# Splitting the initialisation of the node accumulator across the first pipeline turns of the scalar engine

A Trainium2 kernel in raw Bass, reviewed for correctness before it was run.

## The reference

~~~python
import numpy as np
import jax
import jax.numpy as jnp
def _softmax(x, axis=-1):
    return jax.nn.softmax(x, axis=axis)
def _gelu(x):
    return jax.nn.gelu(x, approximate=True)
def _silu(x):
    return jax.nn.silu(x)
def _sigmoid(x):
    return jax.nn.sigmoid(x)
def _layernorm(x, axis=-1, eps=1e-05):
    m = jnp.mean(x, axis=axis, keepdims=True)
    v = jnp.var(x, axis=axis, keepdims=True)
    return (x - m) / jnp.sqrt(v + eps)
def _scatter_add(tgt, idx, src, axis=0):
    return tgt.at[idx].add(src)
def _segment_sum(src, seg, n):
    return jax.ops.segment_sum(src, seg, n)
kernel_name = 'mk_gnn_resnorm_d2_gnn_r32_5aec2d'
def setup_inputs(seed: int=0):
    np.random.seed(seed)
    _w = jnp.asarray
    def _rec_inputs():
        import jax
        import jax.numpy as jnp
        _gk = jax.random.key(seed)
        x = -0.0005121 + 1.001 * jax.random.normal(jax.random.fold_in(_gk, 1), (50000, 64), jnp.float32)
        src = jax.random.randint(jax.random.fold_in(_gk, 2), (50000,), 0, 50000, jnp.int32)
        dst = jnp.minimum((50000 * jax.random.uniform(jax.random.fold_in(_gk, 3), (50000,)) ** 2.0).astype(jnp.int32), 49999)
        _o = jnp.argsort(dst, stable=True)
        src = src[_o]
        dst = dst[_o]
        edge_attr_64 = -9.77346e-05 + 0.999888 * jax.random.normal(jax.random.fold_in(_gk, 12), (50000, 64), jnp.float32)
        edge_weight = jax.random.uniform(jax.random.fold_in(_gk, 14), (50000,), jnp.float32, 0.0, 0.999999)
        return (x, src, dst, edge_attr_64, edge_weight)
    x, src, dst, edge_attr_64, edge_weight = _rec_inputs()
    def _L0_gnn_setup():
        import jax, jax.numpy as jnp
        import numpy as np
        N = 50000
        E = 25000
        D = 64
        key = jax.random.key(seed)
        k1, k2, k3, k4, k5, k6 = jax.random.split(key, 6)
        node_feats = jax.random.normal(k1, (N, D), dtype=jnp.float32)
        edge_feats = jax.random.normal(k2, (E, D), dtype=jnp.float32)
        src = jax.random.randint(k3, (E,), 0, N, dtype=jnp.int32)
        dst = jnp.sort(jax.random.randint(k4, (E,), 0, N, dtype=jnp.int32))
        lim = 1.0 / np.sqrt(D)
        W = jax.random.uniform(k5, (D, D), minval=-lim, maxval=lim, dtype=jnp.float32)
        b = jax.random.uniform(k6, (D,), minval=-lim, maxval=lim, dtype=jnp.float32)
        return {'node_feats': node_feats, 'edge_feats': edge_feats, 'src': src, 'dst': dst, 'W': W, 'b': b}
    _L0_gnn_all = _L0_gnn_setup()
    _L0_gnn_in = {k: v for k, v in _L0_gnn_all.items() if k in ('W', 'b')}
    del _L0_gnn_all
    def _L1_gnn_setup():
        import jax, jax.numpy as jnp
        import numpy as np
        N_NODES = 3125
        N_EDGES = 50000
        D_IN = 64
        D_OUT = 64
        key = jax.random.key(seed)
        k1, k2, k3, k4, k5 = jax.random.split(key, 5)
        x = jax.random.normal(k1, (N_NODES, D_IN), dtype=jnp.float32)
        edge_index = jax.random.randint(k2, (2, N_EDGES), 0, N_NODES, dtype=jnp.int64)
        edge_weight = jax.random.uniform(k3, (N_EDGES,), dtype=jnp.float32)
        W = jax.random.normal(k4, (D_OUT, D_IN), dtype=jnp.float32) / np.sqrt(D_IN)
        bias = jnp.zeros((D_OUT,), dtype=jnp.float32)
        prelu_w = jnp.array(0.25, dtype=jnp.float32)
        return {'x': x, 'edge_index': edge_index, 'edge_weight': edge_weight, 'W': W, 'bias': bias, 'prelu_w': prelu_w}
    _L1_gnn_all = _L1_gnn_setup()
    _L1_gnn_in = {k: v for k, v in _L1_gnn_all.items() if k in ('W', 'bias', 'prelu_w')}
    del _L1_gnn_all
    return {'x': x, 'src': src, 'dst': dst, 'edge_attr_64': edge_attr_64, 'edge_weight': edge_weight, 'L0_gnn_W': _L0_gnn_in['W'], 'L0_gnn_b': _L0_gnn_in['b'], 'L1_gnn_W': _L1_gnn_in['W'], 'L1_gnn_bias': _L1_gnn_in['bias'], 'L1_gnn_prelu_w': _L1_gnn_in['prelu_w']}
def reference(x, src, dst, edge_attr_64, edge_weight, L0_gnn_W, L0_gnn_b, L1_gnn_W, L1_gnn_bias, L1_gnn_prelu_w):
    import jax
    import jax.numpy as jnp
    def _L0_gnn_ref(node_feats, edge_feats, src, dst, W, b):
        import jax, jax.numpy as jnp
        import numpy as np
        N = 50000
        E = 25000
        D = 64
        m = node_feats[src] + edge_feats
        seg_max = jax.ops.segment_max(m, dst, num_segments=N)
        seg_max = jnp.where(jnp.isfinite(seg_max), seg_max, 0.0)
        ex = jnp.exp(m - seg_max[dst])
        denom = jax.ops.segment_sum(ex, dst, num_segments=N)
        a = ex / jnp.maximum(denom[dst], 1e-38)
        agg = jax.ops.segment_sum(m * a, dst, num_segments=N)
        out = jax.nn.relu(agg @ W.T + b) + node_feats
        return out
    def _L1_gnn_ref(x, edge_index, edge_weight, W, bias, prelu_w):
        import jax, jax.numpy as jnp
        import numpy as np
        N_NODES = 3125
        N_EDGES = 50000
        D_IN = 64
        D_OUT = 64
        N = x.shape[0]
        loop = jnp.arange(N, dtype=edge_index.dtype)
        src = jnp.concatenate([edge_index[0], loop])
        dst = jnp.concatenate([edge_index[1], loop])
        ew = jnp.concatenate([edge_weight, jnp.ones((N,), dtype=edge_weight.dtype)])
        deg = jax.ops.segment_sum(ew, dst, num_segments=N)
        dinv = jnp.where(deg > 0, jax.lax.rsqrt(jnp.maximum(deg, 1e-12)), 0.0)
        norm = dinv[src] * ew * dinv[dst]
        h = x @ W.T
        msg = h[src] * norm[:, None]
        out = jax.ops.segment_sum(msg, dst, num_segments=N) + bias
        return jnp.where(out > 0, out, prelu_w * out)
    edge_index = jnp.stack([src, dst])
    x = _layernorm(x + _L0_gnn_ref(x, edge_attr_64, src, dst, L0_gnn_W, L0_gnn_b), axis=-1)
    x = _layernorm(x + _L1_gnn_ref(x, edge_index, edge_weight, L1_gnn_W, L1_gnn_bias, L1_gnn_prelu_w), axis=-1)
    return x
_drawn_inputs = setup_inputs
def setup_inputs(seed=0):
    import zlib
    import numpy as np
    out = dict(_drawn_inputs(seed))
    spreads = {'L1_gnn_bias': (0.0, 0.1)}
    factors = {}
    for name, (base, spread) in spreads.items():
        noise = np.random.default_rng([zlib.crc32(name.encode()), seed]).standard_normal(out[name].shape)
        drawn = base * np.exp(spread * noise) if base else spread * noise
        out[name] = jnp.asarray(drawn.astype(out[name].dtype))
    for name, factor in factors.items():
        out[name] = (out[name] * factor).astype(out[name].dtype)
    return out
~~~

## The kernel before

This version passed the check below.

Parts that the change does not touch are left out, as marked.

~~~python
import concourse.bass as bass
from concourse import mybir
import numpy as np
from contextlib import ExitStack
F32 = mybir.dt.float32
BF16 = mybir.dt.bfloat16
I32 = mybir.dt.int32
ALU = mybir.AluOpType
ACT = mybir.ActivationFunctionType
AX_X = mybir.AxisListType.X
N = 50000
E = 50000
D = 64
P = 128
BLK = 256
Q = 4
WIN = Q * P
NB = -(-E // BLK)
NW = -(-N // WIN)
HALF_BLOCKS = NB // 2
HALF = HALF_BLOCKS * BLK
COLS = 2 * BLK
CHUNKS = HALF_BLOCKS // 2
SETS = 2 * (-(-(NB + NW) // 8))
EARLY = CHUNKS - 5
STEPS = 4 * SETS
R = D + 1
PAD_NODE = NW * WIN - 1
TAIL_E = E - (NB - 1) * BLK
TAIL_N = N - (NW - 1) * WIN
NODES = NW * Q
BATCH = NODES // CHUNKS
WB = BATCH // Q
BIG = 1.0e38
EPS = 1e-5
def constants():
    p = np.arange(P)
    ident = np.eye(P)
    node_of = np.zeros((P, Q, P))
    node_of[:] = (Q * p[None, :] + np.arange(Q)[:, None])[None] - WIN // 2
    shift = np.zeros((P, P))
    shift[p[:64], p[:64] + 64] = 1.0
    kept = np.concatenate([ident, shift], 1)
    i = np.arange(HALF_BLOCKS)
    order = np.stack([4 * (i // 2) + i % 2, 4 * (i // 2) + 2 + i % 2])
    setup = np.zeros((P, STEPS + 4 * HALF_BLOCKS + 2 * NB + 2 + WIN))
    setup[:, :STEPS] = np.arange(STEPS)
    at = STEPS
    for h_from in range(2):
        for h_to in range(2):
            before = order[h_from][:, None] < order[h_to][None, :]
            setup[:HALF_BLOCKS, at:at + HALF_BLOCKS] = before
            at += HALF_BLOCKS
    for h in range(2):
        setup[i, at + order[h]] = 1.0
        at += NB
    for h in range(2):
        setup[:HALF_BLOCKS, at + h] = order[h]
    setup[:, at + 2:] = node_of.reshape(P, -1)
    return kept.astype(np.float32), setup.astype(np.float32)
def gnn_kernel(nc, x, src, dst, ef, ew, w0t, b0, w1t, b1, slope, kept_d, setup_d, out, rows_d, x1_d, hs_d):
    ctx = ExitStack()
    with ctx:
        def sb(name, shape, dt=F32):
            return ctx.enter_context(nc.sbuf_tensor(name, shape, dt))
        def sem(name):
            return ctx.enter_context(nc.semaphore(name))
        acc_t = sb("acc", [P, NODES * R])
        acc = acc_t[:, :].rearrange("p (w q r) -> p w q r", q=Q, r=R)
        accn = acc_t[:, :].rearrange("p (n r) -> p n r", r=R)
        kept = sb("kept", [P, 256])
        ident = kept[:, 0:128]
        shift = kept[:, 128:256]
        nident = sb("nident", [P, P])
        node_of16 = sb("node_of16", [P, WIN], BF16)
        minus_starts = sb("minus_starts", [P, COLS], BF16)
# ... lines 77 to 88 left out
        w1 = sb("w1", [P, P])
        b0r = sb("b0r", [P, R])
        b1r = sb("b1r", [P, D])
        slo = sb("slo", [P, 1])
        dinv = sb("dinv", [P, NODES])
        cap = sb("cap", [P, CHUNKS, 3])
        fixs = sb("fixs", [P, 16])
# ... lines 96 to 99 left out
        WORK = 14420
        work = sb("work", [P, WORK])
        class Carve:
            def __init__(self, t, end):
                self.t, self.at, self.end = t, 0, end
            def take(self, cols, parts=P):
                self.at += cols
                assert self.at <= self.end
                return self.t[0:parts, self.at - cols:self.at]
        HB = HALF_BLOCKS
        cs = Carve(acc_t, NODES * R)
        setc = cs.take(STEPS + 4 * HB + 2 * NB + 2 + WIN)
        kf = setc[:, 0:STEPS]
# ... lines 113 to 159 left out
        rows_w = [ca.take(8 * R) for _ in range(2)]
        rows = [t.rearrange("p (n r) -> p n r", r=R) for t in rows_w]
        parts_w = [ca.take(8 * 3 * R // 2).bitcast(BF16) for _ in range(2)]
        parts = [t.rearrange("p (n s r) -> p n s r", s=3, r=R) for t in parts_w]
        cb = Carve(work, WORK)
        xin = [cb.take(8 * D) for _ in range(4)]
# ... lines 166 to 169 left out
        xdt = [cb.take(8 * D) for _ in range(2)]
        var, mean, rstd, rdin = [cb.take(NODES) for _ in range(4)]
        g3 = [cb.take(8 * D) for _ in range(4)]
        rows3_w = [cb.take(8 * R) for _ in range(2)]
# ... lines 174 to 177 left out
        bank = [ctx.enter_context(nc.psum_tensor(f"bank{i}", [P, 512], F32)) for i in range(8)]
        m_p, n_p, q_p = bank[0:2], bank[2], bank[3]
        h_p = bank[2:4]
        names = """passed pads nat_d nat_s nat_w flags_d misc_d consts_d weights_d dch src_ready ppe0 ppe1 ppe2 cst16 sources tables acc_init
        tr m_ready colmax max_ready z_ready relu_ready exp_ready sum_ready mex_ready den_ready rc_ln rc_ready q_ready w_ready
        captured fix_row fix_pe fix_q fix_a fix_store
        deg_max dinv_sqrt dinv_ready z1 z z_sum z_cen z_sq z_sum2 z_var z_std z_rstd  x1_t x1_tc hsp hs_out hs_acc x1m p3_clear
        o_sc o_b o_neg o_x o_z o_sum o_cen o_sq o_sum2 o_var o_std o_rstd o_out""".split()
        S = {n: sem("s_" + n) for n in names}
# ... lines 187 to 201 left out
        def first(c, ring=2):
            return isinstance(c, int) and c < ring
        def uses(u, ring=2):
            return -(-(CHUNKS - u) // ring)
        def staged(eng, *stages):
            stages = [(*st, CHUNKS)[:4] for st in stages]
            deep = max(lag for lag, _, _, _ in stages)
            assert all(lag + n >= CHUNKS // 4 * 4 for lag, _, _, n in stages)
            head = (deep + 7) // 4
            def turn(c, r, i):
                for lag, f, ring, n in stages:
                    if not isinstance(c, int) or 0 <= c - lag < n:
                        u = (r - lag) % ring
                        f(c - lag, u, (4 // ring) * i + (r - lag - u) // ring)
# ... lines 216 to 226 left out
        def add(eng, instr, p, k, ready, sums):
# ... lines 228 to 230 left out
            a = acc[:, bass.ds(w, 1), :, 0:cols].rearrange("p w q r -> p (w q) r")
            if not (isinstance(k, int) and k == 0):
                eng.wait_ge(p["added"], k)
            instr.tensor_tensor(a, a, sums[:, :, 0:cols], ALU.add).then_inc(p["added"], 1)
        def load_step(eng, p, k, n, v):
            if isinstance(k, int) and k == STEPS - 1:
                j = NB
            else:
# ... lines 239 to 264 left out
        LAST = (CHUNKS - 1) * WB * WIN
# ... lines 266 to 271 left out
        def _(sp):
# ... lines 273 to 295 left out
            sp.dma_start(fpi[0:HB, 1:2], dst.rearrange("(a n) -> a n", n=1)[HALF - 1:HALF + (HB - 1) * BLK:BLK, :], allow_slow_non_contiguous=True).then_inc(S["misc_d"], 16)
            sp.dma_start(n0i, dst[HALF - 1:HALF].rearrange("(a n) -> a n", a=1).broadcast_to([P, 1])).then_inc(S["misc_d"], 16)
            for t, d in ((w0, w0t), (w1, w1t)):
                for h in range(2):
                    sp.dma_start(t[h * D:(h + 1) * D, h * D:(h + 1) * D], d).then_inc(S["weights_d"], 16)
            sp.dma_start(b0r[:, 0:D], b0.rearrange("(a n) -> a n", a=1).broadcast_to([P, D])).then_inc(S["weights_d"], 16)
            sp.dma_start(b1r[:, :], b1.rearrange("(a n) -> a n", a=1).broadcast_to([P, D])).then_inc(S["weights_d"], 16)
            sp.dma_start(slo[:, :], slope.broadcast_to([P, 1])).then_inc(S["weights_d"], 16)
            def load_idx(c, u, table):
                sp.dma_start(idx_now[u][:, :], at(table[:, :], 8 * c, 8)).then_inc(s_idx[u], 16)
            def load_ef(c, u, i):
                if not first(c, 4):
                    sp.wait_ge(S["tr"], c - 3)
                for h in range(2):
                    d = g1[u].rearrange("p (n h f) -> p n h f", n=4, h=2)[:, :, h, :]
                    if isinstance(c, int) and c == CHUNKS - 1 and h == 1:
                        r0 = (NB - 2) * BLK
                        sp.dma_start(d[:, 0:2, :], ef[r0:r0 + BLK, :].rearrange("(n p) f -> p n f", p=P)).then_inc(s_ef[u], 16)
                        sp.dma_start(d[0:TAIL_E, 2:3, :].rearrange("p t f -> p (t f)"), ef[r0 + BLK:E, :]).then_inc(s_ef[u], 16)
                    else:
                        sp.dma_start(d, ef[bass.ds(c * COLS + h * HALF, COLS), :].rearrange("(n p) f -> p n f", p=P)).then_inc(s_ef[u], 16)
                if isinstance(c, int) and c == 0:
                    sp.wait_ge(S["sources"], 1)
                load_idx(c, u, idx)
# ... lines 320 to 332 left out
            def wait_tables(c, u, i):
                if isinstance(c, int) and c == 0:
                    sp.wait_ge(S["tables"], 1)
            staged(sp, (7, store_rows(ph[0], parts_w), 2), (0, load_ef, 4), (8, wait_tables, 2), (8, load_set(sp, ph[0]), 2, EARLY))
            sp.wait_ge(S["fix_row"], 1)
            sp.dma_start(rows_d[NB * P:(NB + 1) * P, :], fixrow[:, :, :, :].rearrange("p t s r -> p (t s r)")).then_inc(S["fix_store"], 16)
            late_sets(ph[0])
            def load_x(b, u, i):
                if not first(b, 4):
                    sp.wait_ge(S["z"], b - 3)
                tv = xin[u].rearrange("p (w f) -> p w f", w=WB)
                if isinstance(b, int) and b == CHUNKS - 1:
                    sp.dma_start(tv[:, 0:WB - 1, :], full_windows(x)).then_inc(s_xin[u], 16)
                    sp.dma_start(tv[0:TAIL_N // Q, WB - 1, :], short_window(x)).then_inc(s_xin[u], 16)
# ... lines 347 to 354 left out
            sp.wait_ge(ph[0]["added"], STEPS)
            staged(sp, (8, store_x1, 4), (11, store_h, 2), (0, load_x, 4))
            def next_idx(c, u, i):
                if not first(c, 4):
                    sp.wait_ge(ph[1]["hi"], c - 3)
                load_idx(c, u, idx_h)
            staged(sp, (5, store_rows(ph[1], parts3_w), 2), (0, next_idx, 4), (6, load_set(sp, ph[1]), 2, EARLY))
            late_sets(ph[1])
            for u in range(4):
# ... lines 364 to 369 left out
            def store_out(b, u, i):
                sp.wait_ge(S["o_out"], b + 1)
                tv = x1s[u].rearrange("p (w f) -> p w f", w=WB)
                if isinstance(b, int) and b == CHUNKS - 1:
                    sp.dma_start(full_windows(out), tv[:, 0:WB - 1, :]).then_inc(s_outst[u], 16)
                    sp.dma_start(short_window(out), tv[0:TAIL_N // Q, WB - 1, :]).then_inc(s_outst[u], 16)
                else:
                    sp.dma_start(win_view(out, b), tv).then_inc(s_outst[u], 16)
            staged(sp, (10, store_out, 4), (0, load_x1, 4))
            for u in range(4):
                sp.wait_ge(s_outst[u], 16 * (uses(u, 4) + (1 if u == (CHUNKS - 1) % 4 else 0)))
        @block.gpsimd
        def _(pool):
            def gather1(c, u, i):
                pool.wait_ge(s_idx[u], 16 * (i + 1))
                pool.wait_ge(s_ef[u], 32 * (i + 1) + (16 if isinstance(c, int) and c == CHUNKS - 1 else 0))
                held(pool)
                for h in range(2):
                    for b in range(2):
                        for t in range(2):
                            n, o = (2 * h + b) * 2 + t, ((2 * b + t) * 2 + h) * D
                            nc.gpsimd.indirect_dma_start(
                                g1[u][:, o:o + D], None, x[:, :],
                                bass.IndirectOffsetOnAxis(ap=idx_now[u][:, n:n + 1], axis=0),
                                compute_op=ALU.add).then_inc(s_gath[u], 16)
            staged(pool, (0, gather1, 4))
            def late_adds(p):
                with pool.Fori(EARLY // 2, SETS // 2) as i:
# ... lines 398 to 400 left out
            late_adds(ph[0])
            def nodes(b):
                return accn[:, bass.ds(8 * b, 8), 0:D]
            def by_node(t, b):
                return t[:, bass.ds(8 * b, 8)].unsqueeze(2).broadcast_to([P, 8, D])
            def add_x(b, u, i):
                pool.wait_ge(S["z1"], b + 1)
                nc.gpsimd.tensor_tensor(nodes(b), nodes(b), xin[u].rearrange("p (n f) -> p n f", f=D), ALU.add).then_inc(S["z"], 1)
            def x1_mul(b, u, i):
                pool.wait_ge(S["z_rstd"], b + 1)
                if not first(b, 4):
                    pool.wait_ge(s_x1st[u], 16 * i)
                    pool.wait_ge(S["x1_t"], b - 3)
                nc.gpsimd.tensor_tensor(x1s[u].rearrange("p (n f) -> p n f", f=D), nodes(b), by_node(rstd, b), ALU.mult).then_inc(S["x1m"], 1)
            staged(pool, (0, add_x, 4), (6, x1_mul, 4))
            for u in range(2):
                pool.wait_ge(s_hsst[u], 16 * uses(u))
            def gather3(c, u, i):
                pool.wait_ge(s_idx[u], 16 * (uses(u, 4) + i + 1))
                held(pool)
                for n in range(8):
                    nc.gpsimd.indirect_dma_start(g3[u][:, n * D:(n + 1) * D], None, hs_d[:, :],
                        bass.IndirectOffsetOnAxis(ap=idx_now[u][:, n:n + 1], axis=0)).then_inc(s_g3[u], 16)
            staged(pool, (0, gather3, 4))
            late_adds(ph[1])
            def add_bias(b, u, i):
                pool.wait_ge(S["o_sc"], b + 1)
                nc.gpsimd.tensor_tensor(nodes(b), nodes(b), b1r[:, :].unsqueeze(1).broadcast_to([P, 8, D]), ALU.add).then_inc(S["o_b"], 1)
            def add_x1(b, u, i):
                pool.wait_ge(S["o_neg"], b + 1)
                pool.wait_ge(s_x1in[u], 16 * (i + 1))
                nc.gpsimd.tensor_tensor(xds[u % 2], xds[u % 2], xin[u], ALU.add).then_inc(S["o_x"], 1)
            def out_mul(b, u, i):
                pool.wait_ge(S["o_rstd"], b + 1)
                if not first(b, 4):
                    pool.wait_ge(s_outst[u], 16 * i)
                nc.gpsimd.tensor_tensor(x1s[u].rearrange("p (n f) -> p n f", f=D), nodes(b), by_node(rstd, b), ALU.mult).then_inc(S["o_out"], 1)
            staged(pool, (1, add_bias, 2), (3, add_x1, 4), (8, out_mul, 4))
        @block.scalar
        def _(act):
            act.wait_ge(S["tables"], 1)
            act.wait_ge(S["weights_d"], 16 * 7)
            nc.scalar.activation(accn[:, :, :], b0r[:, :].unsqueeze(1).broadcast_to([P, NODES, R]), ACT.Copy).then_inc(S["acc_init"], 1)
            nc.scalar.preload_act_table_set("natural_log_exp_and_others")
            def copy_m(c, u, i):
                act.wait_ge(S["tr"], c + 1)
                if not first(c):
                    act.wait_ge(S["mex_ready"], c - 1)
                nc.scalar.activation(m_s[u], m_p[u][:, :], ACT.Copy).then_inc(S["m_ready"], 1)
            def recip(c, u, i):
                act.wait_ge(S["den_ready"], c + 1)
                if not first(c):
                    act.wait_ge(S["q_ready"], c - 1)
                nc.scalar.activation(rden[u], run_den[u][:, 1:], ACT.Ln).then_inc(S["rc_ln"], 1)
                act.wait_ge(S["rc_ln"], c + 1)
                nc.scalar.activation(rden[u], rden[u], ACT.Exp, scale=-1.0).then_inc(S["rc_ready"], 1)
            def exps(c, u, i):
                act.wait_ge(S["z_ready"], c + 1)
                if not first(c):
                    act.wait_ge(S["sum_ready"], c - 1)
                nc.scalar.activation(dec[u], m_p[u][:, :], ACT.Relu)
                nc.scalar.activation(ex[u], m_p[u][:, :], ACT.Relu, scale=-1.0).then_inc(S["relu_ready"], 1)
                act.wait_ge(S["relu_ready"], c + 1)
                nc.scalar.activation(dec[u], dec[u], ACT.Exp, scale=-1.0)
                nc.scalar.activation(ex[u], ex[u], ACT.Exp, scale=-1.0).then_inc(S["exp_ready"], 1)
            def high_part(p, r, t, u, c):
                act.wait_ge(p["rows_ready"], c + 1)
                nc.scalar.activation(t[u][:, :, 0, :], r[u][:, :, :], ACT.Copy).then_inc(p["hi"], 1)
            def middle_part(p, r, t):
                def f(c, u, i):
                    act.wait_ge(p["mid_in"], c + 1)
                    nc.scalar.activation(t[u][:, :, 1, :], r[u][:, :, :], ACT.Copy).then_inc(p["mid"], 1)
                return f
            def mask_rows(c, u, i):
                act.wait_ge(S["w_ready"], c + 1)
                if not first(c):
                    act.wait_ge(ph[0]["stored"][u], 16 * i)
                held(act)
                for h in range(2):
                    for b in range(2):
                        for t in range(2):
                            o = ((2 * b + t) * 2 + h) * D
                            nc.scalar.activation(rows[u][:, (2 * h + b) * 2 + t, 0:D], q_p[:, o:o + D], ACT.Copy,
                                                 scale=at(emit[:, t, h, :], 2 * c + b))
                    last = nc.scalar.activation(rows[u].rearrange("p (h b t) r -> p h b t r", h=2, b=2)[:, h, :, :, D],
                                                ewe[:, :, h, bass.ds(2 * c, 2)].rearrange("p t b -> p b t"), ACT.Copy)
                last.then_inc(ph[0]["rows_ready"], 1)
                high_part(ph[0], rows, parts, u, c)
            def capture(c, u, i):
                act.wait_ge(S["sum_ready"], c + 1)
                held(act)
                col = act.value_load(at(captab[0:1, :], c), min_val=0, max_val=COLS - 1)
                nc.scalar.activation(cap[:, bass.ds(c, 1), :].rearrange("p c a -> p a c"), msa[u][:, :, bass.ds(1 + col, 1)], ACT.Copy).then_inc(S["captured"], 1)
            staged(act, (2, recip, 2), (1, exps, 2), (4, middle_part(ph[0], rows, parts), 2), (0, copy_m, 2), (3, mask_rows, 2), (1, capture, 2))
            act.wait_ge(S["fix_q"], 1)
            nc.scalar.activation(fixs[:, 9:11], fixs[:, 7:9], ACT.Exp).then_inc(S["fix_a"], 1)
            def late_moves(p):
                act.wait_ge(p["added"], 4 * EARLY)
                all_stored(act, p)
                cols = R if p is ph[0] else D
                for v in range(2):
                    for n in (1, 3):
                        load_step(act, p, 4 * (EARLY + v) + n, n, v)
                def two_sets(i, last):
                    for v in range(2):
                        for n in range(4):
                            k = 8 * i + 4 * v + n
                            act.wait_ge(p["mm"], k + 1)
                            act.wait_ge(p["added"], k - 7)
                            nc.scalar.activation(moved[:, 4 * v + n, :, 0:cols], uslot(n, v, True)[:, :, 0:cols], ACT.Copy).then_inc(p["moved"], 1)
                            if n % 2 and not last:
                                load_step(act, p, k + 8, n, v)
                with act.Fori(EARLY // 2, SETS // 2 - 2) as i:
                    two_sets(i, False)
                act.wait_ge(S["fix_store"], 16)
                two_sets(SETS // 2 - 2, False)
                two_sets(SETS // 2 - 1, True)
            late_moves(ph[0])
            nc.scalar.preload_act_table_set("sqrt_and_others")
            act.wait_ge(S["deg_max"], 1)
            nc.scalar.activation(dinv[:, :], dinv[:, :], ACT.Sqrt).then_inc(S["dinv_sqrt"], 1)
            def square(cen, sum2, done):
                def f(b, u, i):
                    act.wait_ge(S[cen], b + 1)
                    if not first(b):
                        act.wait_ge(S[sum2], b - 1)
                    held(act)
                    nc.scalar.activation(sq[u].rearrange("p (n f) -> p n f", f=D), accn[:, bass.ds(8 * b, 8), 0:D], ACT.Square).then_inc(S[done], 1)
                return f
            def deviation(var_ready, done):
                def f(b, u, i):
                    act.wait_ge(S[var_ready], b + 1)
                    held(act)
                    nc.scalar.activation(at(rstd, 8 * b, 8), at(var, 8 * b, 8), ACT.Sqrt).then_inc(S[done], 1)
                return f
            def evac2(b, u, i):
                act.wait_ge(S["x1_t"], b + 1)
                if not first(b):
                    act.wait_ge(S["hsp"], b - 1)
                nc.scalar.activation(xdt[u], m_p[u][:, :], ACT.Copy).then_inc(S["x1_tc"], 1)
            def scale_h(b, u, i):
                act.wait_ge(S["hsp"], b + 1)
# ... lines 543 to 546 left out
                for n in range(BATCH):
                    last = nc.scalar.activation(hst[u][:, n * D:(n + 1) * D], h_p[u][:, n * D:(n + 1) * D], ACT.Copy,
                                                scale=at(dinv[:, :], BATCH * b + n))
                last.then_inc(S["hs_out"], 1)
            staged(act, (2, square("z_cen", "z_sum2", "z_sq"), 2), (8, evac2, 2), (4, deviation("z_var", "z_std"), 2), (9, scale_h, 2))
            def weight_rows(c, u, i):
                act.wait_ge(s_g3[u], 128 * (i + 1))
# ... lines 554 to 557 left out
                for h in range(2):
                    for b in range(2):
                        for t in range(2):
                            n = (2 * h + b) * 2 + t
                            last = nc.scalar.activation(rows3[v][:, n, 0:D], g3[u][:, n * D:(n + 1) * D], ACT.Copy,
                                                        scale=at(ewe[:, t, h, :], 2 * c + b))
                last.then_inc(ph[1]["rows_ready"], 1)
                high_part(ph[1], rows3, parts3, v, c)
            act.wait_ge(S["p3_clear"], 1)
            staged(act, (2, middle_part(ph[1], rows3, parts3), 2), (1, weight_rows, 4))
            late_moves(ph[1])
            act.wait_ge(ph[1]["added"], STEPS)
            held(act)
            def scale_sum(b, u, i):
                for n in range(BATCH):
                    o = at(accn, BATCH * b + n)[:, :, 0:D]
                    last = nc.scalar.activation(o, o, ACT.Copy, scale=at(dinv[:, :], BATCH * b + n))
                last.then_inc(S["o_sc"], 1)
            staged(act, (0, scale_sum, 2), (5, square("o_cen", "o_sum2", "o_sq"), 2), (6, deviation("o_var", "o_std"), 2))
        @block.vector
        def _(dve):
# ... lines 579 to 583 left out
            V = nc.vector
# ... lines 585 to 592 left out
            V.memset(w1[:, :], 0.0)
            V.memset(b0r[:, :], 1.0)
            V.memset(one, 1.0)
            V.memset(fixrow[:, :, :, :], 0.0)
# ... lines 597 to 618 left out
            for h in range(2):
                V.tensor_copy(spread[:, :, h * D:(h + 1) * D],
                              ident[0:2 * CHUNKS, h * CHUNKS:(h + 1) * CHUNKS].unsqueeze(2).broadcast_to([2 * CHUNKS, CHUNKS, D]))
            V.tensor_scalar(nident[:, :], ident, -1.0, None, ALU.mult)
            V.tensor_copy(fwi[:, 0:2], fpi)
# ... lines 624 to 657 left out
            link(V.tensor_scalar(sc[:, 3:4], sc[:, 0:1], -1.0, 0.0, ALU.add, ALU.max))
            link(V.tensor_scalar(sc[:, 6:7], sc[:, 4:5], -float(WIN), 1.0, ALU.mult, ALU.add))
            link(V.tensor_tensor(sc[:, 5:6], sc[:, 6:7], sc[:, 1:2], ALU.add))
            link(V.tensor_tensor(sc[:, 5:6], sc[:, 5:6], sc[:, 2:3], ALU.mult))
            link(V.tensor_scalar(capf, kf[0:1, 0:CHUNKS + 1], -float(COLS), sc[:, 3:4], ALU.mult, ALU.add))
            link(V.tensor_scalar(capf, capf, 0.0, float(COLS - 1), ALU.max, ALU.min))
            V.tensor_copy(captab[:, :], capf)
            link(V.tensor_copy(sci[:, 1:2], sc[:, 3:4]))
            link(V.tensor_single_scalar(sci[:, 1:2], sci[:, 1:2], 9, ALU.arith_shift_right))
            V.tensor_copy(captab[:, CHUNKS:CHUNKS + 1], sci[:, 1:2])
            dve.wait_ge(S["ppe2"], 1)
            for t in range(2):
                V.scalar_tensor_tensor(rel[:, t, :], kf, -float(WIN), bank[t][:, 0:STEPS], ALU.mult, ALU.add)
            V.tensor_tensor(rowf, bank[4][0:1, 0:STEPS], kf[0:1, :], ALU.add)
            V.tensor_copy(rowj, bank[5][0:1, 0:STEPS])
            link(V.tensor_scalar(sc[:, 7:8], sc[:, 5:6], -1.0 - WIN // 2, None, ALU.add))
            V.tensor_copy(rel[0:1, 0, STEPS - 1:], sc[:, 7:8])
            V.tensor_copy(rowf[:, STEPS - 1:], sc[:, 4:5])
            link(V.memset(rowj[:, STEPS - 1:], float(NB - 1)))
            link(V.tensor_scalar(rowf, rowf, float(NW - 1), None, ALU.min))
            V.tensor_copy(wtab[:, :], rowf)
            V.tensor_copy(jtab[:, :], rowj)
            V.tensor_single_scalar(quad, idx[:, :], 2, ALU.arith_shift_right)
            V.tensor_single_scalar(win, idx[:, :], 9, ALU.arith_shift_right)
            link(V.tensor_copy(idxf, idx[:, :]))
            V.tensor_copy(quad_f, quad)
            link(V.tensor_copy(win_f, win))
            link(V.scalar_tensor_tensor(idxf, quad_f, float(NODES - Q), idxf, ALU.mult, ALU.add))
            link(V.scalar_tensor_tensor(idxf, win_f, float(Q - P * NODES), idxf, ALU.mult, ALU.add))
            link(V.tensor_copy(idx_h[:, :], idxf))
            V.memset(sc[:, 15:16], 0.0).then_inc(S["tables"], 1)
            def build(p, n):
                def f(s, v, i):
                    if not (isinstance(s, int) and s == 0):
                        dve.wait_ge(p["mm"], 4 * s + n - 3)
                    for t in range(2):
                        last = V.tensor_scalar(onehot[:, n, t, :], node_of16[:, :], at(rel[:, t, :], 4 * s + n), None, ALU.is_equal)
                    last.then_inc(p["built"], 1)
                return f
            def add_step(p, n):
                def f(s, v, i):
                    if p is ph[0] and n == 0 and isinstance(s, int) and s == 0:
                        dve.wait_ge(S["acc_init"], 1)
                    add(dve, V, p, 4 * s + n, "mm", uslot(n, v, False))
                return f
            def steps_of(p, lag):
                return [st for n in range(4) for st in ((lag + 1, add_step(p, n), 2, EARLY), (lag, build(p, n), 2, EARLY))]
            def late_sets(p):
                with dve.Fori(EARLY, SETS) as s:
                    for n in range(4):
                        dve.wait_ge(p["mm"], 4 * s + n - 3)
                        for t in range(2):
                            last = V.tensor_scalar(onehot[:, n, t, :], node_of16[:, :], at(rel[:, t, :], 4 * s + n), None, ALU.is_equal)
                        last.then_inc(p["built"], 1)
            def after_high(p, r, t):
                def f(c, u, i):
                    dve.wait_ge(p["hi"], c + 1)
                    V.tensor_tensor(r[u][:, :, :], r[u][:, :, :], t[u][:, :, 0, :], ALU.subtract).then_inc(p["mid_in"], 1)
                return f
            def low_part(p, r, t):
                def f(c, u, i):
                    dve.wait_ge(p["mid"], c + 1)
                    V.tensor_tensor(t[u][:, :, 2, :], r[u][:, :, :], t[u][:, :, 1, :], ALU.subtract).then_inc(p["parts_ready"], 1)
                return f
            def scan_max(c, u, i):
                dve.wait_ge(S["m_ready"], c + 1)
                if not (isinstance(c, int) and c == 0):
                    dve.wait_ge(S["max_ready"], c)
                if not first(c):
                    dve.wait_ge(S["z_ready"], c - 1)
                    dve.wait_ge(S["captured"], c - 1)
                V.tensor_copy(run_max[u][:, 0:1], run_max[1 - u][:, COLS:]).then_inc(S["colmax"], 1)
                dve.wait_ge(S["colmax"], c + 1)
                V.tensor_tensor_scan(run_max[u][:, 1:], n_p[:, :], m_s[u], run_max[u][:, 0:1], ALU.add, ALU.max).then_inc(S["max_ready"], 1)
            def scan_sums(c, u, i):
                dve.wait_ge(S["exp_ready"], c + 1)
                if not first(c):
                    dve.wait_ge(S["rc_ready"], c - 1)
                if not (isinstance(c, int) and c == 0):
                    dve.wait_ge(S["sum_ready"], c)
                V.tensor_tensor_scan(run_den[u][:, 1:], dec[u], ex[u], run_den[1 - u][:, COLS:], ALU.mult, ALU.add).then_inc(S["den_ready"], 1)
                V.tensor_tensor(mex[u], m_s[u], ex[u], ALU.mult).then_inc(S["mex_ready"], 1)
                dve.wait_ge(S["mex_ready"], c + 1)
                V.tensor_tensor_scan(run_sum[u][:, 1:], dec[u], mex[u], run_sum[1 - u][:, COLS:], ALU.mult, ALU.add).then_inc(S["sum_ready"], 1)
            def quotient(c, u, i):
# ... lines 743 to 746 left out
                V.scalar_tensor_tensor(q1[u], rden[u], 1.0e38, run_sum[u][:, 1:], ALU.min, ALU.mult).then_inc(S["q_ready"], 1)
            staged(dve, *steps_of(ph[0], 7), (4, low_part(ph[0], rows, parts), 2), (2, quotient, 2),
                   (1, scan_sums, 2), (0, scan_max, 2), (3, after_high(ph[0], rows, parts), 2))
            def fix_crossing():
                dve.wait_ge(S["captured"], CHUNKS)
# ... lines 752 to 773 left out
            dve.wait_ge(ph[0]["added"], STEPS)
            V.tensor_scalar(dinv[:, :], accn[:, :, D], 1.0e-12, None, ALU.max).then_inc(S["deg_max"], 1)
            V.tensor_scalar(rdin, accn[:, :, D], 0.0, None, ALU.is_gt)
            dve.wait_ge(S["dinv_sqrt"], 1)
            link(V.reciprocal(dinv[:, :], dinv[:, :]))
            link(V.tensor_tensor(dinv[:, :], dinv[:, :], rdin, ALU.mult))
            def nodes(b):
                return accn[:, bass.ds(8 * b, 8), 0:D]
            def by_node(t, b):
                return t[:, bass.ds(8 * b, 8)].unsqueeze(2).broadcast_to([P, 8, D])
            def relu_x(b, u, i):
                dve.wait_ge(s_xin[u], 16 * (i + 1) + (16 if isinstance(b, int) and b == CHUNKS - 1 else 0))
                V.scalar_tensor_tensor(nodes(b), nodes(b), 0.0, xin[u].rearrange("p (n f) -> p n f", f=D), ALU.max, ALU.add).then_inc(S["z1"], 1)
            def centre(ready, summed, done):
# ... lines 788 to 805 left out
            def keep_h(b, u, i):
                dve.wait_ge(S["hs_out"], b + 1)
                dve.wait_ge(S["x1m"], b + 1)
                V.tensor_copy(nodes(b), hst[u].rearrange("p (n f) -> p n f", f=D)).then_inc(S["hs_acc"], 1)
            staged(dve, (0, relu_x, 4), (3, variance("z_sq", "z_sum2", "z_var"), 2), (1, centre("z", "z_sum", "z_cen"), 2),
                   (5, inverse("z_std", "z_rstd"), 2), (10, keep_h, 2))
            dve.wait_ge(S["hs_acc"], CHUNKS)
# ... lines 813 to 815 left out
            for u in range(2):
                dve.wait_ge(s_hsst[u], 16 * uses(u))
            staged(dve, *steps_of(ph[1], 5), (2, low_part(ph[1], rows3, parts3), 2),
                   (1, after_high(ph[1], rows3, parts3), 2))
            late_sets(ph[1])
# ... lines 821 to 826 left out
            def residual(b, u, i):
                dve.wait_ge(S["o_x"], b + 1)
                V.scalar_tensor_tensor(nodes(b), nodes(b), 0.0, xds[u].rearrange("p (n f) -> p n f", f=D), ALU.max, ALU.add).then_inc(S["o_z"], 1)
            staged(dve, (6, variance("o_sq", "o_sum2", "o_var"), 2), (4, residual, 2), (4, centre("o_z", "o_sum", "o_cen"), 2),
                   (2, negatives, 2), (7, inverse("o_std", "o_rstd"), 2))
        @block.tensor
        def _(pe):
            T = nc.tensor
# ... lines 835 to 857 left out
            def steps(p, s, v, i, alone):
                for n in range(4):
                    k = 4 * s + n
                    pe.wait_ge(p["steprow"][4 * v + n], 16 * (i + 1))
                    pe.wait_ge(p["built"], k + 1)
                    if alone and not (isinstance(s, int) and s < EARLY + 2):
                        pe.wait_ge(p["moved"], k - 7 - 4 * EARLY)
                    elif alone:
                        pe.wait_ge(p["added"], 4 * EARLY)
                    elif not (isinstance(s, int) and s == 0):
                        pe.wait_ge(p["added"], k - 3)
                    u = uslot(n, v, alone)
                    cols = R if p is ph[0] else D
                    for q in range(Q):
                        for t in range(2):
                            for part in range(3):
                                last = T.matmul(u[:, q, 0:cols], onehot[:, n, t, q * P:(q + 1) * P], steprow[:, 4 * v + n, t, part, 0:cols],
                                                start=(t == 0 and part == 0), stop=(t == 1 and part == 2))
                    last.then_inc(p["mm"], 1)
            def early_sets(p):
# ... lines 878 to 915 left out
            pe.wait_ge(S["weights_d"], 16 * 7)
            staged(pe, (1, against_max, 2), (0, transposes, 4), (3, product, 2), (7, early_sets(ph[0]), 2, EARLY))
            pe.wait_ge(ph[0]["added"], 4 * EARLY)
            pe.wait_ge(S["sum_ready"], CHUNKS)
# ... lines 920 to 943 left out
def kernel(x, src, dst, edge_attr_64, edge_weight, L0_gnn_W, L0_gnn_b, L1_gnn_W, L1_gnn_bias, L1_gnn_prelu_w):
# ... lines 945 to 955 left out
    args = [nc.dram_tensor("in_" + n, a.shape, mybir.dt.from_np(a.dtype), kind="ExternalInput").ap() for n, a in arrays.items()]
    args.append(nc.dram_tensor("out_0", (N, D), F32, kind="ExternalOutput").ap())
    for n, shape in (("rows", ((NB + 1) * P, 2 * 3 * R)), ("x1", (P * NODES, D)), ("hs", (P * NODES, D))):
        args.append(nc.dram_tensor(n + "_dram", shape, BF16 if n == "rows" else F32, kind="Internal").ap())
# ... lines 960 to 963 left out
~~~

## The change

The accumulator `acc` must hold the layer-0 bias, and 1.0 in its degree column, before the first window sum is added. The change removes the one large scalar-engine copy ahead of the edge pipeline. It writes the same values in `INIT_TURNS = 8` slices, one at the end of each of the first eight pipeline turns, so that the first chunks of edges do not wait behind it. The vector engine now waits for all eight slices before its first add.

~~~diff
--- before.py
+++ after.py
@@ -30,8 +30,9 @@
 TAIL_N = N - (NW - 1) * WIN
 NODES = NW * Q
 BATCH = NODES // CHUNKS
 WB = BATCH // Q
+INIT_TURNS = 8
 BIG = 1.0e38
 EPS = 1e-5
 def constants():
     p = np.arange(P)
@@ -439,9 +440,8 @@
         @block.scalar
         def _(act):
             act.wait_ge(S["tables"], 1)
             act.wait_ge(S["weights_d"], 16 * 7)
-            nc.scalar.activation(accn[:, :, :], b0r[:, :].unsqueeze(1).broadcast_to([P, NODES, R]), ACT.Copy).then_inc(S["acc_init"], 1)
             nc.scalar.preload_act_table_set("natural_log_exp_and_others")
             def copy_m(c, u, i):
                 act.wait_ge(S["tr"], c + 1)
                 if not first(c):
@@ -490,9 +490,13 @@
                 act.wait_ge(S["sum_ready"], c + 1)
                 held(act)
                 col = act.value_load(at(captab[0:1, :], c), min_val=0, max_val=COLS - 1)
                 nc.scalar.activation(cap[:, bass.ds(c, 1), :].rearrange("p c a -> p a c"), msa[u][:, :, bass.ds(1 + col, 1)], ACT.Copy).then_inc(S["captured"], 1)
-            staged(act, (2, recip, 2), (1, exps, 2), (4, middle_part(ph[0], rows, parts), 2), (0, copy_m, 2), (3, mask_rows, 2), (1, capture, 2))
+            def init_sums(c, u, i):
+                if isinstance(c, int) and c < INIT_TURNS:
+                    n = NODES // INIT_TURNS
+                    nc.scalar.activation(accn[:, c * n:(c + 1) * n, :], b0r[:, :].unsqueeze(1).broadcast_to([P, n, R]), ACT.Copy).then_inc(S["acc_init"], 1)
+            staged(act, (2, recip, 2), (1, exps, 2), (4, middle_part(ph[0], rows, parts), 2), (0, copy_m, 2), (3, mask_rows, 2), (1, capture, 2), (0, init_sums, 2))
             act.wait_ge(S["fix_q"], 1)
             nc.scalar.activation(fixs[:, 9:11], fixs[:, 7:9], ACT.Exp).then_inc(S["fix_a"], 1)
             def late_moves(p):
                 act.wait_ge(p["added"], 4 * EARLY)
@@ -696,9 +700,9 @@
                 return f
             def add_step(p, n):
                 def f(s, v, i):
                     if p is ph[0] and n == 0 and isinstance(s, int) and s == 0:
-                        dve.wait_ge(S["acc_init"], 1)
+                        dve.wait_ge(S["acc_init"], INIT_TURNS)
                     add(dve, V, p, 4 * s + n, "mm", uslot(n, v, False))
                 return f
             def steps_of(p, lag):
                 return [st for n in range(4) for st in ((lag + 1, add_step(p, n), 2, EARLY), (lag, build(p, n), 2, EARLY))]
~~~

## The check

The check is the build for the chip, then a run in the instruction-level simulator with its race detector on. The run must end, and the outputs must be finite and agree with the reference within bounds. The ways it can end:

A. it passes
B. a data race: two accesses to the same memory (SBUF, PSUM or DRAM) that nothing orders, a PSUM bank conflict among them
C. a semaphore race: a wait that different increments can meet, or an increment or clear that is not ordered with a wait and can change what the wait sees
D. deadlock or hang: instructions wait on each other for ever, whether the build finds the cycle, the simulator stops, or the run times out
E. NaN or inf turns up in an output or on the way
F. wrong values: finite, but they differ from the reference by more than the check allows
G. a read of memory that was never written or still holds another tile's data, or an access out of bounds
H. the build refuses the kernel: no space, an operand or instruction that the hardware rules do not allow, or a check of the builder such as low-precision accumulation
I. the chip stops the program with an error

## The review, before the run

**Does every slice get emitted, once?** `init_sums` acts only if `isinstance(c, int) and c < INIT_TURNS`, so it depends on how many turns `staged` unrolls. The largest lag in the ACT list is 4 (`middle_part`), so `head = (4 + 7) // 4 = 2`. A unit of `head` is four turns, as `(4 // ring) * i + ...` shows, so turns 0 to 7 carry integer `c`. At lag 0 this gives exactly eight slices.

In the rolled loop `c` is not an int, so nothing is emitted. In the tail `c` is at least 48. The assert `lag + n >= CHUNKS // 4 * 4` holds as 49 >= 48. The unrolling lines of `staged` are not shown, so this count deserves the least trust. The bound c >= deep + 4, which `first(c, 4)` needs inside the loop, agrees with it.

**Coverage.** NW = 98, so NODES = 392 and n = 49. Eight slices of 49 cover 392 nodes with no remainder. Both operands have shape [128, 49, 65].

**Counts.** `acc_init` gets 8 increments, all from ACT in program order. The wait is `dve.wait_ge(S["acc_init"], INIT_TURNS)`, which only the complete set can meet. It stands before the first add (s = 0, n = 0), and later DVE adds follow in program order. The Pool's late adds are ordered behind those through `added`.

**Aliasing.** `cs = Carve(acc_t, ...)` puts setup tables in the accumulator's bytes. ACT keeps `act.wait_ge(S["tables"], 1)` before the pipeline. The old copy overwrote this memory immediately after that wait and passed. Writing later on the same engine cannot expose an earlier reader. The visible users of `acc` after setup all come after the DVE wait.

**Source.** `b0r` is a tensor of its own. The `16 * 7` wait on `weights_d` matches four weight loads, `b0r`, `b1r` and `slo`. No shown line rewrites `b0r` afterwards.

**Deadlock.** This is the real new risk, because DVE turn 8 starts with an add that now needs ACT turn 7 to finish.

- `recip(5)` needs `den_ready` 6, produced in DVE turn 6.
- `exps(6)` needs `against_max(6)` in PE turn 7, fed by `scan_max(6)` in DVE turn 6.
- `middle_part(3)` needs `after_high(3)`, in DVE turn 6.
- `copy_m(7)` needs `mex_ready` 6, from DVE turn 6, and `transposes(7)`.
- `mask_rows(4)` needs `product(4)` and `stored[0]` at 32. That is `store_rows(2)`, first in SP turn 9, fed by `low_part(2)` in DVE turn 6.
- `capture(6)` needs `scan_sums(6)`, in DVE turn 7.

SP turn 8 issues `load_set(0)`, the first use of its step-row slots, so it should need no matmul to retire. PE turn 7 runs `early_sets(0)` last, after the work ACT needs. DVE's own `after_high(4)` in turn 7 already waited for `mask_rows(4)`. The only additions are `capture(6)` and the slices, and neither needs DVE turn 8. No cycle is found.

**Activation table.** `Copy` now runs after `preload_act_table_set("natural_log_exp_and_others")`. The Trainium skill's page "ScalarE: Activation LUTs" lists copy among the filler functions present in every set, and `copy_m` already relies on this.

**Other rules.** The addresses are static, as in the removed copy, and no PSUM is touched. The values are identical, so the numerics do not move.

Chances: A 0.93, B 0.02, C 0.01, D 0.02, E 0.003, F 0.008, G 0.003, H 0.005, I 0.001.

Forecast: A

## The result

The version passed the check.

## Which parts matter

Each of these was run through the same check:

- the change without its part at lines 443 to 443 (from `nc.scalar.activation(accn[:, :, :], b0r[:, :].unsqueeze(1).broadcast_t`) of the kernel before: failed with a data race ("RaceCondition: Single-core race (core 0) / WRITE(acc) without proper synchronization with prior op WRITE(acc) which is Activation instruction #1, but this WRITE is only synchronized with Activation instructions through #0. / Prior Instruction I-4554 : ACT Activation wait:S[s_weights_d]>=112 out=[dt.float32@acc_set:[[25480, 128], [1, 25480]]] in=[dt.float32@b0r_set:[[65, 128], [0, 392], [1, 65]], 0, 1, 0] func=ActivationFunctionType.Copy  update:S[s_acc_init]++1")
- the change without its part at lines 494 to 494 (from `staged(act, (2, recip, 2), (1, exps, 2), (4, middle_part(ph[0], rows, `) of the kernel before: deadlocked ("DeadlockException: Deadlock detected! / simulate(): machine quiescent with 5 timeline(s) still parked — deadlock: /   core 0 I-12658: parked on SemWait { wait: SyncWait { sync_type: semaphore, id: 175, ant_name: Some("s_built_1"), wait_mode: sem_ge_imm, wait_value: Some(5), wait_reg: None }, receive_overhead_ns: 12 }")
- the change without its part at lines 700 to 700 (from `dve.wait_ge(S["acc_init"], 1)`) of the kernel before: passed the check

## Why

**All eight slices are emitted.** `init_sums` acts only when `isinstance(c, int) and c < INIT_TURNS`. The deepest ACT lag is 4, so `head = (4 + 7) // 4` is 2. At four turns per unit, turns 0 to 7 carry an integer `c`. Part of `staged` is left out, but the pass closes this. In the code shown only the slices increment `acc_init`, and the DVE waits for `INIT_TURNS`, so fewer than eight would have stopped the kernel.

**Without the slices it stops.** With the `init_sums` and `staged` part left out, nothing shown increments `acc_init`, and the run deadlocked.

- On the DVE, set 0 is built in turn 7. The first add (s = 0, n = 0) heads turn 8, before the build of step 4 in the same turn. It waits for `acc_init`, which stays at 0.
- On the PE, step 4 waits for `built` at k + 1 = 5, while only four builds have run.
- The message shows `s_built_1` parked at 5. This fits the PE waiting behind the DVE in the first phase, though the lines that name the semaphores are left out.

**Coverage.** NODES is 392 and n is 49, so `c * n:(c + 1) * n` gives eight disjoint slices with no remainder. A count of 6 would give n = 65 and leave two nodes holding old bytes (not run).

**Overlapping writes.** Keeping the old copy beside the slices failed with a race. The prior write is the whole-`acc` ACT copy. The later write is not named, but the first slice fits: no ACT wait ahead of it in turn 0 covers the old copy. The DVE add fits less well: it waits for 8, and in ACT program order the old copy's increment is among the first eight. The passing version has no overlap among the slices, so they need no semaphore between them.

**No cycle at the first add.** Slice 7 ends ACT turn 7, after `capture(6)`, which needs `scan_sums(6)` in DVE turn 7. The waiting add is in DVE turn 8, so the holder needs nothing behind the waiter.

A ninth slice, in turn 8, would break this. With `INIT_TURNS = 9` alone it would not be emitted, since by the count above turn 8 no longer carries an integer `c`, and the wait for 9 could not be met. If turn 8 were unrolled as well, ACT would run `capture(7)` before that slice. That capture needs `scan_sums(7)`, which stands behind the waiting add in DVE turn 8. By count either is a deadlock (not run).

**The wait value was not needed for this pass.** With the wait left at 1, the check still passed. A likely reason is that other waits cover most slices:

- `after_high(4)`, last in DVE turn 7, waits for `hi` at 5. ACT issues that increment in turn 7, after slices 0 to 6.
- `low_part(4)` in DVE turn 8 waits for `mid` at 5, which follows slice 7.

Only the four adds of set 0 run before that second wait. Slice 7 holds nodes 343 to 391, windows 85 to 97. The sorted, skewed `dst` puts the first edges of the two halves near windows 0 and 24. The step tables are partly left out, so this is inferred.

**Not settled.** No run shows whether a wait of 1 is safe for other `dst` values. The value 8 puts all eight slices before the first add without that argument. Nothing shown measures whether the split saves time.

## On a chip

The pass gives no chip time, so whether the first chunks of edges start sooner is open. The slices now run as `ACT.Copy` after `preload_act_table_set("natural_log_exp_and_others")`; the Trainium skill's page "ScalarE: Activation LUTs" says copy is in every set, but also that a function missing from the active set writes wrong results without a fault. The kernel's `copy_m` already relies on the same pairing.

## The review in hindsight

The forecast was right. The step that decided it was the turn-by-turn count under "Deadlock": it listed what each ACT stage of turn 7 needs from the DVE and found only `capture(6)` and the slices added, "and neither needs DVE turn 8". The head count, eight integer turns against `INIT_TURNS = 8`, was the other support. The review named it as deserving the least trust, and the pass of a wait for 8 confirms it.

The review did not say how tight this is. Eight is also the most the cycle argument allows, because `capture(7)` in ACT turn 8 needs DVE turn 8.

It treated the raised wait as what orders the adds behind the complete set. That is correct by count, but the run with the wait left at 1 also passed. The review did not look at which other waits already cover the slices. This is a gap in the account and does not affect the forecast.

## What to carry to other kernels

When one initialising write is split over the turns of a pipeline, count the turns that are really emitted, the increments they give and the wait that collects them. Then check that the last piece needs nothing that stands behind that wait on the other engine. Remove the old write: keeping it beside the slices was reported as a race between two writes of `acc`. A pass with a weaker wait does not show that the weaker wait is safe, since other waits or this data may have covered the gap, so keep the count that needs neither.
